# A change to a kernel

A Trainium2 kernel in Tile for eight cores. Each change is traced through the code before it is run; then its result is given, and at the end why.

## The inputs

From the reference program:

~~~python
kernel_name = 'mk_sandwich_d1_jaxref_r4_b2c2d7'
_drawn_inputs = setup_float32
def setup_float32(seed: int=0):
    np.random.seed(seed)
    _w = jnp.asarray
    def _L0_attn_setup():
        import jax, jax.numpy as jnp
        import numpy as np
        import math
        B, T, D = (4, 1024, 512)
        H = 16
        HD = D // H
        L = 64
        K_TOP = 4
        key = jax.random.key(0)
        ks = jax.random.split(key, 10)
        lim = 1.0 / math.sqrt(D)
        u = lambda k, shape: jax.random.uniform(k, shape, jnp.float32, -lim, lim)
        return {'hidden_states': jax.random.normal(ks[0], (B, T, D), jnp.float32), 'Wq': u(ks[1], (D, D)), 'bq': u(ks[2], (D,)), 'Wk': u(ks[3], (D, D)), 'bk': u(ks[4], (D,)), 'Wv': u(ks[5], (D, D)), 'bv': u(ks[6], (D,)), 'Wo': u(ks[7], (D, D)), 'bo': u(ks[8], (D,)), 'latent_keys': jax.random.normal(ks[9], (L, D), jnp.float32) * 0.1}
    _L0_attn_in = _L0_attn_setup()
    def _L0_ffn_setup():
        import jax, jax.numpy as jnp
        import numpy as np
        D_MODEL = 512
        D_EXPERT = 2048
        EPS = 1e-08
        def ternary_quant(w):
            scale = jnp.mean(jnp.abs(w)) + EPS
            q = jnp.clip(jnp.round(w / scale), -1.0, 1.0) * scale
            return w + jax.lax.stop_gradient(q - w)
        key = jax.random.key(0)
        k_x, k_up, k_gate, k_down = jax.random.split(key, 4)
        std_in = 1.0 / np.sqrt(D_MODEL)
        std_exp = 1.0 / np.sqrt(D_EXPERT)
        return {'x': jax.random.normal(k_x, (4, 512, D_MODEL), dtype=jnp.float32), 'W_up': jax.random.normal(k_up, (D_EXPERT, D_MODEL), dtype=jnp.float32) * std_in, 'W_gate': jax.random.normal(k_gate, (D_EXPERT, D_MODEL), dtype=jnp.float32) * std_in, 'W_down': jax.random.normal(k_down, (D_MODEL, D_EXPERT), dtype=jnp.float32) * std_exp}
    _L0_ffn_in = _L0_ffn_setup()
    _d = {'L0_attn_hidden_states': _L0_attn_in['hidden_states'], 'L0_attn_Wq': _L0_attn_in['Wq'], 'L0_attn_bq': _L0_attn_in['bq'], 'L0_attn_Wk': _L0_attn_in['Wk'], 'L0_attn_bk': _L0_attn_in['bk'], 'L0_attn_Wv': _L0_attn_in['Wv'], 'L0_attn_bv': _L0_attn_in['bv'], 'L0_attn_Wo': _L0_attn_in['Wo'], 'L0_attn_bo': _L0_attn_in['bo'], 'L0_attn_latent_keys': _L0_attn_in['latent_keys'], 'L0_ffn_W_up': _L0_ffn_in['W_up'], 'L0_ffn_W_gate': _L0_ffn_in['W_gate'], 'L0_ffn_W_down': _L0_ffn_in['W_down']}
    _x0 = _d['L0_attn_hidden_states']
    _d['L0_attn_hidden_states'] = jax.random.normal(jax.random.fold_in(jax.random.key(0), 1), (2, 2048, 512), dtype=_x0.dtype)
    del _x0
    return _d
def setup_float32(seed=0):
    import zlib
    import numpy as np
    out = dict(_drawn_inputs(seed))
    spreads = {}
    factors = {'L0_attn_bq': 3.303}
    for name, (base, spread) in spreads.items():
        noise = np.random.default_rng([zlib.crc32(name.encode()), seed]).standard_normal(out[name].shape)
        drawn = base * np.exp(spread * noise) if base else spread * noise
        out[name] = jnp.asarray(drawn.astype(out[name].dtype))
    for name, factor in factors.items():
        out[name] = (out[name] * factor).astype(out[name].dtype)
    return out
def setup_inputs():
    return {k: jnp.asarray(v).astype(jnp.bfloat16) for k, v in setup_float32(0).items()}
~~~

## The kernel

This version passes the check below.

~~~python
from concourse import mybir
from concourse.masks import make_identity
A = mybir.AluOpType
AF = mybir.ActivationFunctionType
ET = mybir.EngineType
BF = mybir.dt.bfloat16
F32 = mybir.dt.float32
X = mybir.AxisListType.X
SCALE = 32.0 ** -0.5
ALL = [list(range(8))]
NT = 4
PEC = 0.066
VERBOSE = True
FILL = False
WARM_TO = 12.0
def input_shard_spec():
    s = ("core_a", "core_b", "hbm")
    return {
        "L0_attn_hidden_states": (None, s, None),
        "L0_ffn_W_up": (s, None),
        "L0_ffn_W_gate": (s, None),
        "L0_ffn_W_down": (None, s),
    }
class Buf:
    def __init__(self, name, shape, dt, tag=None, bufs=1, space="sb"):
        self.name, self.shape, self.dt, self.tag, self.bufs, self.space = name, shape, dt, tag, bufs, space
        self.tile, self.users, self.left, self.free_at = None, 0, 0, 0.0
    def __getitem__(self, k):
        return self.tile[k]
class Node:
    __slots__ = ("engs", "fn", "reads", "writes", "prio", "deps", "succ", "nd", "ready", "idx", "eng", "start", "end",
                 "allocs", "bufs", "tail", "floor", "tab", "cols")
class Graph:
    LAT = 0.16
    def __init__(self):
        self.nodes, self.lastw, self.readers = [], {}, {}
    def add(self, engs, fn, reads=(), writes=(), prio=0, tail=None, floor=0.0, tab=None, cols=0):
        n = Node()
        n.engs, n.fn, n.prio, n.idx = engs, fn, prio, len(self.nodes)
        n.reads, n.writes, n.tail, n.floor, n.tab, n.cols = reads, writes, tail, floor, tab, cols
        deps = set()
        for k in reads:
            if k in self.lastw:
                deps.add(self.lastw[k])
        for k in writes:
            if k in self.lastw:
                deps.add(self.lastw[k])
            deps.update(self.readers.get(k, ()))
        deps.discard(n)
        for k in reads:
            self.readers.setdefault(k, []).append(n)
        for k in writes:
            self.lastw[k] = n
            self.readers[k] = []
        n.deps, n.succ, n.nd, n.ready = deps, [], len(deps), floor
        for d in deps:
            d.succ.append(n)
        n.bufs = {(k[0] if isinstance(k, tuple) else k) for k in (*reads, *writes)}
        n.bufs = [b for b in n.bufs if isinstance(b, Buf) and b.tag]
        n.allocs = []
        for b in n.bufs:
            b.users += 1
        self.nodes.append(n)
        return n
    TICK, WARM, FAST, COLD = 3.41, 3060, 0.066, 0.1067
    def pe_cost(self, s, cols, ticks):
        c = 0.0
        while cols > 0:
            k = int((s + c) // self.TICK)
            per = (self.FAST if ticks.get(k - 1, 0) >= self.WARM else self.COLD) / 128
            room = (k + 1) * self.TICK - (s + c) + 1e-6
            take = min(cols, room / per)
            cols -= take
            c += take * per
        return c
    def pe_book(self, s, cols, ticks):
        while cols > 0:
            k = int(s // self.TICK)
            per = (self.FAST if ticks.get(k - 1, 0) >= self.WARM else self.COLD) / 128
            room = (k + 1) * self.TICK - s + 1e-6
            take = min(cols, room / per)
            ticks[k] = ticks.get(k, 0) + take
            cols -= take
            s += take * per
    def schedule(self, filler=None, warm_from=0.0, warm_to=0.0):
        free, slots, held, ticks, tab = {}, {}, set(), {}, None
        for n in self.nodes:
            for b in n.bufs:
                b.left = b.users
                slots.setdefault(b.tag, [0.0] * b.bufs)
        pending = [n for n in self.nodes if n.nd == 0]
        order = []
        while pending:
            best = None
            for n in pending:
                need = {}
                r = n.ready
                ok = True
                for b in n.bufs:
                    if b not in held:
                        need[b.tag] = need.get(b.tag, 0) + 1
                for tag, c in need.items():
                    fs = sorted(slots[tag])
                    if len(fs) < c:
                        ok = False
                        break
                    r = max(r, fs[c - 1])
                if not ok:
                    continue
                mine = None
                for e, c in n.engs.items():
                    p = n.prio[0 if e == "PE" else 1] if isinstance(n.prio, tuple) else n.prio
                    s = max(r, free.get(e, 0.0))
                    if e == "ACT" and n.tab and n.tab != tab:
                        s = max(r, free.get(e, 0.0) + 1.3)
                    if e == "PE":
                        c = self.pe_cost(s, n.cols, ticks)
                    if mine is None or s + c < mine[0][2]:
                        mine = ((s, p, s + c, n.idx), n, e, s, c)
                if best is None or self.better(mine[0], best[0]):
                    best = mine
            assert best is not None, "schedule is stuck: " + str([n.idx for n in pending])
            _, n, e, s, c = best
            if e == "PE":
                f0 = max(free.get(e, 0.0), warm_from)
                gap = min(s, warm_to) - f0 - 0.1
                if filler is not None and gap > 0.1:
                    per = self.pe_cost(f0, 128, ticks)
                    k = int(gap / per)
                    if k:
                        f = Node()
                        f.idx, f.eng, f.start, f.end, f.bufs = n.idx, "PE", f0, f0 + k * per, []
                        f.fn = lambda e, k=k: filler(k)
                        self.pe_book(f0, 128 * k, ticks)
                        order.append(f)
                c = self.pe_cost(s, n.cols, ticks)
                self.pe_book(s, n.cols, ticks)
            if e == "ACT" and n.tab:
                tab = n.tab
            n.eng, n.start, n.end = e, s, s + c
            free[e] = n.end
            pending.remove(n)
            order.append(n)
            vis = n.end + (n.tail if n.tail is not None else self.LAT + (0.06 if e == "PE" else 0.0))
            for b in n.bufs:
                if b not in held:
                    held.add(b)
                    slots[b.tag].remove(min(slots[b.tag]))
                b.free_at = max(b.free_at, vis)
                b.left -= 1
                if b.left == 0:
                    slots[b.tag].append(b.free_at)
            for m in n.succ:
                lat = 0.0 if (m.engs.keys() == {"PE"} and e == "PE") else vis - n.end
                m.ready = max(m.ready, n.end + lat)
                m.nd -= 1
                if m.nd == 0:
                    pending.append(m)
        return sorted(order, key=lambda n: (n.start, n.idx))
    @staticmethod
    def better(a, b):
        if a[0] < b[0] - 0.02:
            return True
        if a[0] > b[0] + 0.02:
            return False
        return a[1:] < b[1:]
def kernel(tc, ins, outs):
    nc = tc.nc
    out = outs[0] if isinstance(outs, (list, tuple)) else outs
    x_in = ins["L0_attn_hidden_states"]
    mm = nc.tensor.matmul
    ENG = {"DVE": nc.vector, "ACT": nc.scalar, "POOL": nc.gpsimd}
    g = Graph()
    consts = []
    def const(name, shape, dt):
        b = Buf(name, shape, dt)
        consts.append(b)
        return b
    def work(name, shape, dt, bufs=2, tag=None):
        return Buf(name, shape, dt, tag=tag or name, bufs=bufs)
    def bank(name, tag, bufs, dt=F32):
        return Buf(name, [128, 512] if dt == F32 else [128, 1024], dt, tag=tag, bufs=bufs, space="ps")
    xt = const("xt", [128, NT, 512], BF)
    wraw = const("wraw", [128, 3, 1024], BF)
    awt = const("awt", [128, 3, 4, 512], BF)
    aw = [const(f"aw{i}", [128, 4, 512], BF) for i in range(3)]
    lat = const("lat", [128, 512], BF)
    bqp = const("bqp", [128, 512], BF)
    bop = const("bop", [128, 512], BF)
    bo1 = const("bo1", [1, 512], BF)
    bvc = const("bvc", [128, 4], BF)
    small = const("small", [128, 3], F32)
    smallall = const("smallall", [128, 8, 3], F32)
    qs = [const(f"qs{i}", [128, 1024], BF) for i in range(3)]
    wT = const("wT", [128, 3, 1024], BF)
    wall = [const(f"wall{i}", [128, 8, 1024], BF) for i in range(3)]
    gath = [const(f"gath{i}", [128, 8, 512], BF) for i in range(NT)]
    y_out = [const(f"yo{i}", [128, 512], BF) for i in range(NT)]
    x1s = [const(f"x1_{i}", [128, 512], BF) for i in range(NT)]
    x2T = [const(f"x2T{i}", [128, 4, 128], BF) for i in range(NT)]
    ident = const("ident", [128, 128], BF)
    onesf = const("onesf", [128, 128], F32)
    onesb = const("onesb", [128, 128], BF)
    mhalf = const("mhalf", [128, 1], F32)
    lbd = const("lbd", [128, 4, 4, 64], BF)
    lv = const("lv", [128, 8, 128], BF)
    sc = const("sc", [128, 3], F32)
    c192 = const("c192", [128, 1], F32)
    inv = const("inv", [128, 3], F32)
    epsc = const("epsc", [128, 1], F32)
    def evac(dst, src, reads, writes, prio, cols, bf):
        def fn(e):
            d, s = dst(), src()
            if e == "ACT":
                nc.scalar.copy(d, s)
            else:
                nc.vector.tensor_copy(d, s)
        per = cols / 0.96e3 * (0.5 if bf else 1.0)
        g.add({"ACT": 0.05 + cols / 1.2e3, "DVE": 0.065 + per}, fn, reads, writes, prio)
    def dve(cost, fn, reads, writes, prio):
        g.add({"DVE": cost}, lambda e: fn(), reads, writes, prio)
    def act(cost, fn, reads, writes, prio, tab=None):
        g.add({"ACT": cost}, lambda e: fn(), reads, writes, prio, tab=tab)
    def pool(cost, fn, reads, writes, prio):
        g.add({"POOL": cost}, lambda e: fn(), reads, writes, prio)
    def pe(cols, fn, reads, writes, prio):
        g.add({"PE": cols / 128 * PEC}, lambda e: fn(), reads, writes, prio, cols=cols)
    nload = [0]
    def load(nbytes, fn, writes):
        nload[0] += 1
        g.add({"DMA": max(0.38, nbytes / 330e3)}, lambda e: fn(), (), writes, -100 + nload[0], tail=1.0, floor=1.2)
    def load_x(t):
        b, h = divmod(t, 2)
        load(131072, lambda: nc.sync.dma_start(out=xt[:, t, :], in_=x_in[b, h * 128:(h + 1) * 128, :]), [(xt, t)])
    def load_aw(i, lo, hi):
        nm = ("L0_attn_Wq", "L0_attn_Wv", "L0_attn_Wo")[i]
        load(131072 * (hi - lo), lambda: nc.sync.dma_start(
            out=aw[i][:, lo:hi, :], in_=ins[nm].rearrange("(t p) d -> p t d", p=128)[:, lo:hi, :]),
            [(aw[i], o) for o in range(lo, hi)])
    def load_w(i):
        nm = ("L0_ffn_W_up", "L0_ffn_W_gate", "L0_ffn_W_down")[i]
        t = 4 if i == 2 else 2
        load(262144, lambda: nc.sync.dma_start(out=wraw[:, i, :].rearrange("p (t d) -> p t d", t=t),
                                               in_=ins[nm].rearrange("(t p) d -> p t d", p=128)), [(wraw, i)])
    def load_lat(hf):
        load(65536, lambda: nc.sync.dma_start(out=lat[hf * 64:(hf + 1) * 64, :], in_=ins["L0_attn_latent_keys"][:, :]),
             [(lat, hf)])
    load_x(0)
    load_w(0)
    load_w(1)
    load_w(2)
    load_aw(0, 0, 2)
    load_aw(0, 2, 4)
    load_lat(0)
    load_x(1)
    load(1024, lambda: nc.sync.dma_start(out=bqp[0:1, :], in_=ins["L0_attn_bq"].rearrange("(o d) -> o d", o=1)), [(bqp, "r")])
    load_aw(1, 0, 4)
    load_lat(1)
    load_aw(2, 0, 4)
    load(1024, lambda: nc.sync.dma_start(out=bo1[:], in_=ins["L0_attn_bo"].rearrange("(o d) -> o d", o=1)), [bo1])
    load(1024, lambda: nc.sync.dma_start(out=bvc[:], in_=ins["L0_attn_bv"].rearrange("(t p) -> p t", p=128)), [bvc])
    load_x(2)
    load_x(3)
    def aw_transposes(i, prio):
        for oo in range(2):
            ps = bank(f"psw{i}{oo}", "ug", 3, BF)
            def fn(o2, oo=oo, ps=ps):
                o = oo * 2 + o2
                for k in range(4):
                    nc.tensor.transpose(ps[:, k * 256 + o2 * 128:k * 256 + o2 * 128 + 128],
                                        aw[i][:, o, k * 128:(k + 1) * 128], ident[:])
            for o2 in range(2):
                pe(512, lambda o2=o2, fn=fn: fn(o2), [(aw[i], oo * 2 + o2), ident], [(ps, o2)], prio)
            evac(lambda oo=oo: awt[:, i, :, oo * 256:oo * 256 + 256],
                 lambda ps=ps: ps[:].rearrange("p (k d) -> p k d", k=4),
                 [(ps, 0), (ps, 1)], [(awt, i, oo)], prio, 1024, True)
    AWT = lambda i: [(awt, i, 0), (awt, i, 1)]
    def latents(prio):
        ps = bank("pslat", "ug", 3, BF)
        def fn():
            for k in range(4):
                nc.tensor.transpose(ps[:, k * 64:(k + 1) * 64], lat[0:64, k * 128:(k + 1) * 128], ident[0:64, 0:64])
        pe(512, fn, [(lat, 0), ident], [ps], prio)
        for j in range(4):
            dve(0.2, lambda j=j: nc.vector.tensor_copy(
                lbd[32 * j:32 * j + 32, :, j, :], ps[32 * j:32 * j + 32, 0:256].rearrange("p (g l) -> p g l", g=4)),
                [ps, (lbd, "z")], [(lbd, j)], prio)
        for p in range(2):
            for q in range(2):
                pool(0.23, lambda p=p, q=q: nc.gpsimd.tensor_copy(
                    lv[64 * p:64 * p + 64, q::2, (2 * q + p) * 32:(2 * q + p + 1) * 32],
                    lat[64 * p:64 * p + 64, :].rearrange("l (m j d) -> l m j d", m=4, j=4)[:, :, 2 * q + p, :]),
                    [(lat, p), (lv, "z")], [(lv, p, q)], prio + 1)
    LBD = [(lbd, j) for j in range(4)]
    LV = [(lv, p, q) for p in range(2) for q in range(2)]
    def bias_row(prio):
        ps = bank("psbias", "ug", 3)
        def fn():
            for k in range(4):
                mm(ps[0:1, :], bvc[:, k:k + 1], awt[:, 2, k, :], start=(k == 0), stop=(k == 3))
        pe(2600, fn, AWT(2) + [bvc], [ps], prio)
        dve(0.6, lambda: nc.vector.tensor_tensor(bop[0:1, :], ps[0:1, :], bo1[:], A.add), [ps, bo1, (bop, "z")], [(bop, "r")], prio)
    def ffn_weights(cc, prio):
        def bcast(i):
            cc.remote_dma_broadcast_einops(wall[i][:], qs[i][:], remote_sem=cc.sems[1 + i], repeat="R p f -> S p R f")
            cc.wait_inc(cc.sems[1 + i], 16, acquire=[wall[i][:]])
        def bsmall():
            cc.remote_dma_broadcast_einops(smallall[:], small[:], remote_sem=cc.sems[0], repeat="R p f -> S p R f")
            cc.wait_inc(cc.sems[0], 16, acquire=[smallall[:]])
        for i in range(3):
            def fn(e, i=i):
                if e == "ACT":
                    nc.scalar.activation(qs[i][:], wraw[:, i, :], AF.Abs, accum_out=small[:, i:i + 1])
                else:
                    nc.vector.tensor_reduce(small[:, i:i + 1], wraw[:, i, :], X, A.add, apply_absolute_value=True)
            g.add({"ACT": 1.04} if i != 1 else {"DVE": 1.135}, fn, [(wraw, i)], [(small, i), qs[i]], -2)
        g.add({"POOL": 0.06}, lambda e: bsmall(), [(small, 0), (small, 1), (small, 2)], [smallall], -2, tail=4.3)
        for i in range(3):
            ps = bank(f"pswf{i}", "ug", 3, BF)
            def tr(h, i=i, ps=ps):
                for j in range(4 * h, 4 * h + 4):
                    if i < 2:
                        m, k = divmod(j, 4)
                        src = wraw[:, m, i * 512 + k * 128:i * 512 + (k + 1) * 128]
                    else:
                        et, dt_ = divmod(j, 4)
                        src = wraw[:, 2, dt_ * 256 + et * 128:dt_ * 256 + (et + 1) * 128]
                    nc.tensor.transpose(ps[:, j * 128:(j + 1) * 128], src, ident[:])
            for h in range(2):
                pe(512, lambda h=h, tr=tr: tr(h), [(wraw, h if i < 2 else 2), ident], [(ps, h)], prio)
            evac(lambda i=i: wT[:, i, :], lambda ps=ps: ps[:], [(ps, 0), (ps, 1)], [(wT, i, 0), (wT, i, 1)], prio, 1024, True)
        pss = bank("pss", "mm", 2)
        pe(400, lambda: mm(pss[:, 0:24], onesf[:], smallall[:].rearrange("p r f -> p (r f)"), start=True, stop=True),
           [smallall, onesf], [pss], -2)
        def fsc():
            nc.vector.tensor_reduce(sc[:], pss[:, 0:24].rearrange("p (r f) -> p f r", r=8), X, A.add)
        dve(0.1, fsc, [pss], [sc], -2)
        dve(0.07, lambda: nc.vector.tensor_scalar(sc[:], sc[:], 2.0 ** -20, 1e-8, A.mult, A.add), [sc], [sc], -2)
        dve(0.09, lambda: nc.vector.reciprocal(inv[:], sc[:]), [sc], [inv], -2)
        for i in range(3):
            for h in range(2):
                m = h if i < 2 else 2
                lo, hi = h * 512, (h + 1) * 512
                c1 = lambda i=i, lo=lo, hi=hi: wT[:, i, lo:hi]
                def fq1(e, c1=c1, m=m):
                    if e == "ACT":
                        nc.scalar.activation(c1(), c1(), AF.Identity, scale=inv[:, m:m + 1], bias=c192[:])
                    else:
                        nc.vector.tensor_scalar(c1(), c1(), inv[:, m:m + 1], 192.0, A.mult, A.add)
                g.add({"ACT": 0.66, "DVE": 0.26}, fq1, [(wT, i, h), inv, c192], [(wT, i, h)], -2)
                dve(0.2, lambda c1=c1: nc.vector.tensor_scalar(c1(), c1(), 191.0, 193.0, A.max, A.min),
                    [(wT, i, h)], [(wT, i, h)], -2)
                def fq3(e, c1=c1, i=i, lo=lo, hi=hi):
                    ENG[e].tensor_scalar(qs[i][:, lo:hi], c1(), 192.0, None, A.subtract)
                g.add({"DVE": 0.2, "POOL": 0.58}, fq3, [(wT, i, h)], [(qs[i], h), qs[i]], -2)
            g.add({"POOL": 0.06}, lambda e, i=i: bcast(i), [(qs[i], 0), (qs[i], 1)], [(qs[i], "sent")], -2, tail=0.5)
            g.add({"DMA": 5.83}, lambda e: None, [(qs[i], "sent")], [wall[i]], -2, tail=1.5)
        dve(0.07, lambda: nc.vector.tensor_tensor(epsc[:], inv[:, 1:2], inv[:, 2:3], A.mult), [inv], [epsc], 50)
        dve(0.07, lambda: nc.vector.tensor_tensor(epsc[:], epsc[:], epsc[:], A.mult), [epsc], [epsc], 50)
        dve(0.07, lambda: nc.vector.tensor_scalar(epsc[:], epsc[:], 1e-5, None, A.mult), [epsc], [epsc], 50)
    def stats(src, reads, tag, t, prio):
        st = work(f"{tag}st{t}", [128, 6], F32, tag=tag + "st")
        mv = work(f"{tag}mv{t}", [128, 2], F32, tag=tag + "mv")
        dve(0.6, lambda: nc.vector.bn_stats(st[:], src()), reads, [st], prio)
        dve(0.075, lambda: nc.vector.bn_aggr(mv[:], st[:]), [st], [mv], prio)
        return mv
    def rstd(mv, eps, er, tag, t, prio):
        ve = work(f"{tag}ve{t}", [128, 1], F32, tag=tag + "ve")
        r = work(f"{tag}r{t}", [128, 1], F32, tag=tag + "r")
        dve(0.07, lambda: nc.vector.tensor_scalar(ve[:], mv[:, 1:2], eps(), None, A.add), [mv] + er, [ve], prio)
        pool(0.505, lambda: nc.gpsimd.tensor_tensor(r[:], ve[:], mhalf[:], A.pow), [ve, mhalf], [r], prio)
        return r
    def norm(src, reads, tag, t, prio):
        mv = stats(src, reads, tag, t, prio)
        r = rstd(mv, lambda: 1e-5, [], tag, t, prio)
        xn = work(f"{tag}xn{t}", [128, 512], BF, tag=tag + "xn")
        dve(0.32, lambda: nc.vector.tensor_scalar(xn[:], src(), mv[:, 0:1], r[:], A.subtract, A.mult), reads + [mv, r], [xn], prio)
        return xn
    def transpose_in(xn, xT, tag, t, prio):
        ps = bank(f"pst{tag}{t}", "tr", 1, BF)
        def fn():
            for k in range(4):
                nc.tensor.transpose(ps[:, k * 128:(k + 1) * 128], xn[:, k * 128:(k + 1) * 128], ident[:])
        pe(512, fn, [xn, ident], [ps], prio)
        evac(lambda: xT[:].rearrange("p k t -> p (k t)"), lambda: ps[:, 0:512], [ps], [xT], prio, 512, True)
    def affine(ps, mv, r, add, add_key, dst, tag, t, prio):
        nmr = work(f"{tag}nmr{t}", [128, 1], F32, tag=tag + "nmr")
        dve(0.13, lambda: nc.vector.tensor_scalar(nmr[:], mv[:, 0:1], r[:], -1.0, A.mult, A.mult), [mv, r], [nmr], prio)
        yn = work(f"{tag}yn{t}", [128, 512], BF, tag=tag + "yn")
        act(0.66, lambda: nc.scalar.activation(yn[:], ps[:], AF.Identity, scale=r[:], bias=nmr[:]), [ps, r, nmr], [yn], prio)
        dve(0.335, lambda: nc.vector.tensor_tensor(dst[:], yn[:], add(), A.add), [yn, add_key], [dst], prio)
    def attn(t):
        P = (t, t + 10)
        xn = norm(lambda: xt[:, t, :], [(xt, t)], "a", t, P)
        xnT = work(f"xnT{t}", [128, 4, 128], BF, tag="xnT", bufs=3)
        transpose_in(xn, xnT, "a", t, P)
        psq = bank(f"psq{t}", "mm", 2)
        def fq(m):
            o = psq[:, m * 128:(m + 1) * 128]
            for k in range(4):
                mm(o, awt[:, 0, k, m * 128:(m + 1) * 128], xnT[:, k, :], start=(k == 0), stop=False)
            mm(o, bqp[:, m * 128:(m + 1) * 128], onesb[:], start=False, stop=True)
        for m in range(4):
            pe(640, lambda m=m: fq(m), [xnT, (awt, 0, m // 2), (bqp, "r"), (bqp, "z"), onesb], [(psq, m)], P)
        qT = work(f"qT{t}", [128, 4, 128], BF, tag="qT")
        evac(lambda: qT[:].rearrange("p m t -> p (m t)"), lambda: psq[:], [(psq, m) for m in range(4)], [qT], P, 512, False)
        lg = work(f"lg{t}", [128, 16, 64], F32, tag="lgs")
        m8 = work(f"m8{t}", [128, 16, 8], F32, tag="m8")
        d = work(f"d{t}", [128, 16, 64], F32, tag="d", bufs=1)
        e = work(f"e{t}", [128, 16, 64], BF, tag="e")
        for hf in range(2):
            hs = slice(8 * hf, 8 * hf + 8)
            pl = bank(f"pl{t}{hf}", "lg", 2)
            def fl(hf=hf, pl=pl):
                for j in range(2):
                    k = 2 * hf + j
                    mm(pl[:, j * 256:(j + 1) * 256], qT[:, k, :], lbd[:, k, :, :].rearrange("p j l -> p (j l)"), start=True, stop=True)
            pe(512, fl, [qT] + LBD, [pl], P)
            evac(lambda hs=hs: lg[:, hs, :].rearrange("p h l -> p (h l)"), lambda pl=pl: pl[:], [pl], [(lg, hf)], P, 512, False)
        for hf in range(2):
            hs = slice(8 * hf, 8 * hf + 8)
            def fmax(hf=hf, q=0):
                for h in range(8 * hf + 4 * q, 8 * hf + 4 * q + 4):
                    nc.vector.max(m8[:, h, :], lg[:, h, :])
            for q in range(2):
                dve(0.54, lambda fmax=fmax, q=q: fmax(q=q), [(lg, hf)], [(m8, hf, q)], P)
            MX = [(m8, hf, 0), (m8, hf, 1)]
            def fsub(en, hs=hs):
                ENG[en].tensor_tensor(d[:, hs, :], lg[:, hs, :], m8[:, hs, 0:1].broadcast_to([128, 8, 64]), A.subtract)
            g.add({"POOL": 0.99, "DVE": 0.6}, fsub, [(lg, hf)] + MX, [(d, hf)], P)
            act(0.52, lambda hs=hs: nc.scalar.activation(e[:, hs, :], d[:, hs, :], AF.Exp, scale=SCALE), [(d, hf)], [(e, hf)], P, "exp")
        M8 = [(m8, a, b) for a in range(2) for b in range(2)]
        d4 = work(f"d4{t}", [128, 16, 4], F32, tag="d4")
        e4 = work(f"e4{t}", [128, 16, 4], F32, tag="e4")
        s4 = work(f"s4{t}", [128, 16], F32, tag="s4")
        dve(0.135, lambda: nc.vector.tensor_tensor(d4[:], m8[:, :, 0:4], m8[:, :, 0:1].broadcast_to([128, 16, 4]), A.subtract), M8, [d4], P)
        act(0.15, lambda: nc.scalar.activation(e4[:], d4[:], AF.Exp, scale=SCALE), [d4], [e4], P, "exp")
        dve(0.135, lambda: nc.vector.tensor_reduce(s4[:], e4[:], X, A.add), [e4], [s4], P)
        dve(0.17, lambda: nc.vector.reciprocal(s4[:], s4[:]), [s4], [s4], P)
        mask = work(f"mask{t}", [128, 16, 64], BF, tag="mask")
        er = work(f"er{t}", [128, 16, 64], BF, tag="er")
        w = work(f"w{t}", [128, 16, 64], BF, tag="w")
        for hf in range(2):
            hs = slice(8 * hf, 8 * hf + 8)
            dve(0.6, lambda hs=hs: nc.vector.tensor_tensor(
                mask[:, hs, :], lg[:, hs, :], m8[:, hs, 3:4].broadcast_to([128, 8, 64]), A.is_ge),
                [(lg, hf), (m8, hf, 0), (m8, hf, 1)], [(mask, hf)], P)
            def fer(en, hs=hs):
                ENG[en].tensor_tensor(er[:, hs, :], e[:, hs, :], s4[:, hs].unsqueeze(2).broadcast_to([128, 8, 64]), A.mult)
            g.add({"POOL": 0.99, "DVE": 0.6}, fer, [(e, hf), s4], [(er, hf)], P)
            dve(0.335, lambda hs=hs: nc.vector.tensor_tensor(w[:, hs, :], er[:, hs, :], mask[:, hs, :], A.mult),
                [(er, hf), (mask, hf)], [(w, hf)], P)
        pst = bank(f"pswt{t}", "tr", 1, BF)
        wTt = work(f"wTt{t}", [128, 8, 128], BF, tag="wTt")
        wf = lambda: w[:].rearrange("p h l -> p (h l)")
        for hf in range(2):
            def ftr(hf=hf):
                for b in range(4 * hf, 4 * hf + 4):
                    nc.tensor.transpose(pst[:, b * 128:(b + 1) * 128], wf()[:, b * 128:(b + 1) * 128], ident[:])
            pe(512, ftr, [(w, hf), ident], [(pst, hf)], P)
        evac(lambda: wTt[:].rearrange("p b t -> p (b t)"), lambda: pst[:], [(pst, 0), (pst, 1)], [wTt], P, 1024, True)
        psa = bank(f"psa{t}", "mm", 2)
        def fv():
            for m in range(4):
                for k in range(4):
                    mm(psa[:, m * 128:(m + 1) * 128], awt[:, 1, k, m * 128:(m + 1) * 128], xnT[:, k, :],
                       start=(m == 0 and k == 0), stop=False, skip_group_check=True)
        pe(2048, fv, [xnT, (w, 1)] + AWT(1), [psa], P)
        def fw():
            for b in range(8):
                m = b // 2
                mm(psa[:, m * 128:(m + 1) * 128], lv[:, b, :], wTt[:, b, :], start=False, stop=(b == 7), skip_group_check=True)
        pe(1024, fw, [wTt, psa] + LV, [psa], P)
        aT = work(f"aT{t}", [128, 4, 128], BF, tag="aT")
        evac(lambda: aT[:].rearrange("p m t -> p (m t)"), lambda: psa[:], [psa], [aT], P, 512, False)
        pso = bank(f"pso{t}", "mm", 2)
        def fo():
            for k in range(4):
                mm(pso[:], aT[:, k, :], awt[:, 2, k, :], start=(k == 0), stop=False)
            mm(pso[:], onesb[:], bop[:], start=False, stop=True)
        pe(2560, fo, [aT, (bop, "r"), (bop, "z"), onesb] + AWT(2), [pso], P)
        mv = stats(lambda: pso[:], [pso], "o", t, P)
        r = rstd(mv, lambda: 1e-5, [], "o", t, P)
        affine(pso, mv, r, lambda: xt[:, t, :], (xt, t), x1s[t], "o", t, P)
        x2n = norm(lambda: x1s[t][:], [x1s[t]], "f", t, P)
        transpose_in(x2n, x2T[t], "f", t, P)
    def ffn(t, cc):
        P = (20 + t, t)
        hid = work(f"hid{t}", [128, 16, 128], BF, tag="hid")
        for gi in range(4):
            et, r0 = divmod(gi, 2)
            pu = bank(f"pu{t}{gi}", "ug", 3)
            pg = bank(f"pg{t}{gi}", "ug", 3)
            for m, ps in ((0, pu), (1, pg)):
                for j in range(4):
                    def f(m=m, ps=ps, j=j, et=et, r0=r0):
                        r = r0 * 4 + j
                        for k in range(4):
                            c = m * 512 + k * 128
                            mm(ps[:, j * 128:(j + 1) * 128], wall[et][:, r, c:c + 128], x2T[t][:, k, :],
                               start=(k == 0), stop=(k == 3))
                    pe(512, f, [x2T[t], wall[et]], [(ps, j)], P)
            sl = work(f"sl{t}{gi}", [128, 512], BF, tag="sl")
            act(0.57, lambda pu=pu, sl=sl: nc.scalar.activation(sl[:], pu[:], AF.Silu, scale=sc[:, 0:1]),
                [(pu, j) for j in range(4)] + [sc], [sl], P, "silu")
            dve(0.6, lambda pg=pg, sl=sl, gi=gi: nc.vector.tensor_tensor(
                hid[:, gi * 4:(gi + 1) * 4, :].rearrange("p j t -> p (j t)"), sl[:], pg[:], A.mult),
                [sl] + [(pg, j) for j in range(4)], [(hid, gi)], P)
        py = bank(f"py{t}", "mm", 2)
        for gi in range(4):
            def f(gi=gi):
                for i in range(gi * 4, gi * 4 + 4):
                    et, r = divmod(i, 8)
                    mm(py[:], hid[:, i, :], wall[2][:, r, et * 512:(et + 1) * 512], start=(i == 0), stop=(i == 15))
            pe(2048, f, [(hid, gi), wall[2]], [py], P)
        mv = stats(lambda: py[:], [py], "y", t, P)
        r = rstd(mv, lambda: epsc[:], [epsc], "y", t, P)
        affine(py, mv, r, lambda: x1s[t][:], x1s[t], y_out[t], "y", t, P)
        def send(e):
            cc.remote_dma_broadcast_einops(gath[t][:], y_out[t][:], remote_sem=cc.sems[4 + t], repeat="R p f -> S p R f")
            cc.wait_inc(cc.sems[4 + t], 16, acquire=[gath[t][:]])
        g.add({"POOL": 0.06}, send, [y_out[t]], [gath[t]], P, tail=6.0)
        def store(e):
            b, h = divmod(t, 2)
            dst = out[b, :, :].rearrange("(r i) d -> i r d", r=8)[h * 128:(h + 1) * 128, :, :]
            nc.sync.dma_start(out=dst, in_=gath[t][:])
        g.add({"SP": 0.1}, store, [gath[t]], [], P)
    pool(0.9, lambda: make_identity(nc, ident[:]), [], [ident], -5)
    pool(0.46, lambda: nc.gpsimd.memset(bqp[:], 0.0), [], [(bqp, "z")], -4)
    pool(0.88, lambda: nc.gpsimd.memset(lv[:], 0.0), [], [(lv, "z")], 5)
    pool(0.46, lambda: nc.gpsimd.memset(bop[:], 0.0), [], [(bop, "z")], 6)
    dve(0.14, lambda: nc.vector.memset(onesb[:], 1.0), [], [onesb], -4)
    dve(0.01, lambda: nc.vector.memset(mhalf[:], -0.5), [], [mhalf], -5)
    dve(0.54, lambda: nc.vector.memset(lbd[:], 0.0), [], [(lbd, "z")], -4)
    dve(0.01, lambda: nc.vector.memset(c192[:], 192.0), [], [c192], -5)
    dve(0.14, lambda: nc.vector.memset(onesf[:], 1.0), [], [onesf], -3)
    class Late:
        cc = None
        def __getattr__(self, k):
            return getattr(Late.cc, k)
    cc = Late()
    aw_transposes(0, -1)
    latents(-1)
    ffn_weights(cc, 0)
    aw_transposes(1, 0)
    aw_transposes(2, 1)
    bias_row(1)
    for t in range(NT):
        attn(t)
    for t in range(NT):
        ffn(t, cc)
    wb = {}
    def filler(k):
        if "t" not in wb:
            wb["t"] = wb["pool"].tile([128, 512], F32, name="warm", tag="tr", bufs=1)
        for _ in range(k):
            mm(wb["t"][:, 0:128], ident[:], ident[:], start=True, stop=True)
    order = g.schedule(filler if FILL else None, 2.0, WARM_TO)
    if VERBOSE:
        busy = {}
        for n in order:
            busy.setdefault(n.eng, []).append(n.end - n.start)
        print("model end", max(n.end for n in order), {k: round(sum(v), 1) for k, v in busy.items()})
    with (
        tc.sbuf_pool(name="const", bufs=1) as cp,
        tc.sbuf_pool(name="work", bufs=2) as wp,
        tc.psum_pool(name="ps", bufs=1) as pp,
    ):
        for b in consts:
            b.tile = cp.tile(b.shape, b.dt, name=b.name)
        with tc.collective(
            replica_groups=ALL,
            shared_outs=[smallall[:]] + [w[:] for w in wall] + [q[:] for q in gath],
            sems=4 + NT,
        ) as real, tc.manual_schedule(engines={ET.PE, ET.DVE, ET.Activation, ET.Pool, ET.SP}):
            Late.cc = real
            wb["pool"] = pp
            for n in order:
                for b in n.bufs:
                    if b.tile is None:
                        b.tile = (pp if b.space == "ps" else wp).tile(b.shape, b.dt, name=b.name, tag=b.tag, bufs=b.bufs)
                n.fn(n.eng)
~~~

## The check

Each version is built for the chip and then run in the instruction-level simulator with its race detector on. The run must end, and the outputs must be finite and agree with the reference within bounds. A version can fail by a data race, a semaphore race, a deadlock, NaN or inf, wrong values, a read of memory that it has not written, or a refusal by the build. The simulator fills memory that was never written with NaN and refuses most reads of bytes that still belong to an earlier tile. Tile gives a tile its slot at its first write; tiles of one tag take their slots in the order in which the code first writes them, while other ready work may be reordered; a deadlock over slots is found when the kernel is built. The race detector takes semaphore waits and drains, with what follows from them, as order. Queue order serves between TensorE's matmuls and transposes, except in the row-tile case below; on another engine it does not order a compute instruction's write after an earlier compute instruction's read, whatever the distance. It also counts as data races, when nothing orders them, two engines on one PSUM bank and 32-partition quadrant, reads included; two matmuls from different row tiles of one tiling mode into one bank and quadrant; and two Pool instructions in which different Q7 cores both read or both write the same 16 partitions, the cores being counted from each operand's start partition. A wait on an engine's compute instruction covers its earlier compute instructions. Most reads of SBUF or PSUM bytes last written under another tensor's name are refused, padding included.

## Change 1, to the kernel above

~~~diff
--- before.py
+++ after.py
@@ -189,8 +189,8 @@
     bop = const("bop", [128, 512], BF)
     bo1 = const("bo1", [1, 512], BF)
     bvc = const("bvc", [128, 4], BF)
-    small = const("small", [128, 3], F32)
-    smallall = const("smallall", [128, 8, 3], F32)
+    small = const("small", [128, 6], F32)
+    smallall = const("smallall", [128, 8, 6], F32)
     qs = [const(f"qs{i}", [128, 1024], BF) for i in range(3)]
     wT = const("wT", [128, 3, 1024], BF)
     wall = [const(f"wall{i}", [128, 8, 1024], BF) for i in range(3)]
@@ -206,6 +206,7 @@
     lv = const("lv", [128, 8, 128], BF)
     sc = const("sc", [128, 3], F32)
     c192 = const("c192", [128, 1], F32)
+    m192 = const("m192", [128, 1], F32)
     inv = const("inv", [128, 3], F32)
     epsc = const("epsc", [128, 1], F32)
     def evac(dst, src, reads, writes, prio, cols, bf):
@@ -226,25 +227,25 @@
     def pe(cols, fn, reads, writes, prio):
         g.add({"PE": cols / 128 * PEC}, lambda e: fn(), reads, writes, prio, cols=cols)
     nload = [0]
-    def load(nbytes, fn, writes):
+    def load(nbytes, fn, writes, after=()):
         nload[0] += 1
-        g.add({"DMA": max(0.38, nbytes / 330e3)}, lambda e: fn(), (), writes, -100 + nload[0], tail=1.0, floor=1.2)
-    def load_x(t):
+        g.add({"DMA": max(0.38, nbytes / 330e3)}, lambda e: fn(), after, writes, -100 + nload[0], tail=1.0, floor=1.2)
+    def load_x(t, after=()):
         b, h = divmod(t, 2)
-        load(131072, lambda: nc.sync.dma_start(out=xt[:, t, :], in_=x_in[b, h * 128:(h + 1) * 128, :]), [(xt, t)])
-    def load_aw(i, lo, hi):
+        load(131072, lambda: nc.sync.dma_start(out=xt[:, t, :], in_=x_in[b, h * 128:(h + 1) * 128, :]), [(xt, t)], after)
+    def load_aw(i, lo, hi, after=()):
         nm = ("L0_attn_Wq", "L0_attn_Wv", "L0_attn_Wo")[i]
         load(131072 * (hi - lo), lambda: nc.sync.dma_start(
             out=aw[i][:, lo:hi, :], in_=ins[nm].rearrange("(t p) d -> p t d", p=128)[:, lo:hi, :]),
-            [(aw[i], o) for o in range(lo, hi)])
+            [(aw[i], o) for o in range(lo, hi)], after)
     def load_w(i):
         nm = ("L0_ffn_W_up", "L0_ffn_W_gate", "L0_ffn_W_down")[i]
         t = 4 if i == 2 else 2
         load(262144, lambda: nc.sync.dma_start(out=wraw[:, i, :].rearrange("p (t d) -> p t d", t=t),
                                                in_=ins[nm].rearrange("(t p) d -> p t d", p=128)), [(wraw, i)])
-    def load_lat(hf):
+    def load_lat(hf, after=()):
         load(65536, lambda: nc.sync.dma_start(out=lat[hf * 64:(hf + 1) * 64, :], in_=ins["L0_attn_latent_keys"][:, :]),
-             [(lat, hf)])
+             [(lat, hf)], after)
     load_x(0)
     load_w(0)
     load_w(1)
@@ -254,13 +255,14 @@
     load_lat(0)
     load_x(1)
     load(1024, lambda: nc.sync.dma_start(out=bqp[0:1, :], in_=ins["L0_attn_bq"].rearrange("(o d) -> o d", o=1)), [(bqp, "r")])
-    load_aw(1, 0, 4)
-    load_lat(1)
-    load_aw(2, 0, 4)
-    load(1024, lambda: nc.sync.dma_start(out=bo1[:], in_=ins["L0_attn_bo"].rearrange("(o d) -> o d", o=1)), [bo1])
-    load(1024, lambda: nc.sync.dma_start(out=bvc[:], in_=ins["L0_attn_bv"].rearrange("(t p) -> p t", p=128)), [bvc])
-    load_x(2)
-    load_x(3)
+    def late_loads():
+        load_aw(1, 0, 4, SMALL)
+        load_lat(1, SMALL)
+        load_aw(2, 0, 4, SMALL)
+        load(1024, lambda: nc.sync.dma_start(out=bo1[:], in_=ins["L0_attn_bo"].rearrange("(o d) -> o d", o=1)), [bo1], SMALL)
+        load(1024, lambda: nc.sync.dma_start(out=bvc[:], in_=ins["L0_attn_bv"].rearrange("(t p) -> p t", p=128)), [bvc], SMALL)
+        load_x(2, SMALL)
+        load_x(3, SMALL)
     def aw_transposes(i, prio):
         for oo in range(2):
             ps = bank(f"psw{i}{oo}", "ug", 3, BF)
@@ -274,6 +276,7 @@
             evac(lambda oo=oo: awt[:, i, :, oo * 256:oo * 256 + 256],
                  lambda ps=ps: ps[:].rearrange("p (k d) -> p k d", k=4),
                  [(ps, 0), (ps, 1)], [(awt, i, oo)], prio, 1024, True)
+    SMALL = [(small, i, h) for i in range(3) for h in range(2)]
     AWT = lambda i: [(awt, i, 0), (awt, i, 1)]
     def latents(prio):
         ps = bank("pslat", "ug", 3, BF)
@@ -300,7 +303,7 @@
                 mm(ps[0:1, :], bvc[:, k:k + 1], awt[:, 2, k, :], start=(k == 0), stop=(k == 3))
         pe(2600, fn, AWT(2) + [bvc], [ps], prio)
         dve(0.6, lambda: nc.vector.tensor_tensor(bop[0:1, :], ps[0:1, :], bo1[:], A.add), [ps, bo1, (bop, "z")], [(bop, "r")], prio)
-    def ffn_weights(cc, prio):
+    def ffn_weights(cc, prio, then):
         def bcast(i):
             cc.remote_dma_broadcast_einops(wall[i][:], qs[i][:], remote_sem=cc.sems[1 + i], repeat="R p f -> S p R f")
             cc.wait_inc(cc.sems[1 + i], 16, acquire=[wall[i][:]])
@@ -308,13 +311,16 @@
             cc.remote_dma_broadcast_einops(smallall[:], small[:], remote_sem=cc.sems[0], repeat="R p f -> S p R f")
             cc.wait_inc(cc.sems[0], 16, acquire=[smallall[:]])
         for i in range(3):
-            def fn(e, i=i):
-                if e == "ACT":
-                    nc.scalar.activation(qs[i][:], wraw[:, i, :], AF.Abs, accum_out=small[:, i:i + 1])
-                else:
-                    nc.vector.tensor_reduce(small[:, i:i + 1], wraw[:, i, :], X, A.add, apply_absolute_value=True)
-            g.add({"ACT": 1.04} if i != 1 else {"DVE": 1.135}, fn, [(wraw, i)], [(small, i), qs[i]], -2)
-        g.add({"POOL": 0.06}, lambda e: bsmall(), [(small, 0), (small, 1), (small, 2)], [smallall], -2, tail=4.3)
+            for h in range(2):
+                def fn(e, i=i, h=h):
+                    col, src = small[:, h * 3 + i:h * 3 + i + 1], wraw[:, i, h * 512:(h + 1) * 512]
+                    if e == "ACT":
+                        nc.scalar.activation(y_out[3][:], src, AF.Abs, accum_out=col)
+                    else:
+                        nc.vector.tensor_reduce(col, src, X, A.add, apply_absolute_value=True)
+                g.add({"ACT": 0.62, "DVE": 0.6}, fn, [(wraw, i)], [(small, i, h)], -2)
+        then()
+        g.add({"POOL": 0.06}, lambda e: bsmall(), SMALL, [smallall], -2, tail=3.0)
         for i in range(3):
             ps = bank(f"pswf{i}", "ug", 3, BF)
             def tr(h, i=i, ps=ps):
@@ -330,12 +336,11 @@
                 pe(512, lambda h=h, tr=tr: tr(h), [(wraw, h if i < 2 else 2), ident], [(ps, h)], prio)
             evac(lambda i=i: wT[:, i, :], lambda ps=ps: ps[:], [(ps, 0), (ps, 1)], [(wT, i, 0), (wT, i, 1)], prio, 1024, True)
         pss = bank("pss", "mm", 2)
-        pe(400, lambda: mm(pss[:, 0:24], onesf[:], smallall[:].rearrange("p r f -> p (r f)"), start=True, stop=True),
-           [smallall, onesf], [pss], -2)
-        def fsc():
-            nc.vector.tensor_reduce(sc[:], pss[:, 0:24].rearrange("p (r f) -> p f r", r=8), X, A.add)
-        dve(0.1, fsc, [pss], [sc], -2)
-        dve(0.07, lambda: nc.vector.tensor_scalar(sc[:], sc[:], 2.0 ** -20, 1e-8, A.mult, A.add), [sc], [sc], -2)
+        def fsum():
+            for r in range(16):
+                mm(pss[:, 0:3], onesf[:], smallall[:].rearrange("p r (h f) -> p (r h) f", h=2)[:, r, :], start=(r == 0), stop=(r == 15))
+        pe(400, fsum, [smallall, onesf], [pss], -2)
+        dve(0.09, lambda: nc.vector.tensor_scalar(sc[:], pss[:, 0:3], 1e-8, None, A.add), [pss], [sc], -2)
         dve(0.09, lambda: nc.vector.reciprocal(inv[:], sc[:]), [sc], [inv], -2)
         for i in range(3):
             for h in range(2):
@@ -351,8 +356,11 @@
                 dve(0.2, lambda c1=c1: nc.vector.tensor_scalar(c1(), c1(), 191.0, 193.0, A.max, A.min),
                     [(wT, i, h)], [(wT, i, h)], -2)
                 def fq3(e, c1=c1, i=i, lo=lo, hi=hi):
-                    ENG[e].tensor_scalar(qs[i][:, lo:hi], c1(), 192.0, None, A.subtract)
-                g.add({"DVE": 0.2, "POOL": 0.58}, fq3, [(wT, i, h)], [(qs[i], h), qs[i]], -2)
+                    if e == "ACT":
+                        nc.scalar.activation(qs[i][:, lo:hi], c1(), AF.Identity, bias=m192[:])
+                    else:
+                        nc.vector.tensor_scalar(qs[i][:, lo:hi], c1(), 192.0, None, A.subtract)
+                g.add({"DVE": 0.2, "ACT": 0.57}, fq3, [(wT, i, h), m192], [(qs[i], h), qs[i]], -2)
             g.add({"POOL": 0.06}, lambda e, i=i: bcast(i), [(qs[i], 0), (qs[i], 1)], [(qs[i], "sent")], -2, tail=0.5)
             g.add({"DMA": 5.83}, lambda e: None, [(qs[i], "sent")], [wall[i]], -2, tail=1.5)
         dve(0.07, lambda: nc.vector.tensor_tensor(epsc[:], inv[:, 1:2], inv[:, 2:3], A.mult), [inv], [epsc], 50)
@@ -427,7 +435,7 @@
             MX = [(m8, hf, 0), (m8, hf, 1)]
             def fsub(en, hs=hs):
                 ENG[en].tensor_tensor(d[:, hs, :], lg[:, hs, :], m8[:, hs, 0:1].broadcast_to([128, 8, 64]), A.subtract)
-            g.add({"POOL": 0.99, "DVE": 0.6}, fsub, [(lg, hf)] + MX, [(d, hf)], P)
+            g.add({"POOL": 0.99}, fsub, [(lg, hf)] + MX, [(d, hf)], P)
             act(0.52, lambda hs=hs: nc.scalar.activation(e[:, hs, :], d[:, hs, :], AF.Exp, scale=SCALE), [(d, hf)], [(e, hf)], P, "exp")
         M8 = [(m8, a, b) for a in range(2) for b in range(2)]
         d4 = work(f"d4{t}", [128, 16, 4], F32, tag="d4")
@@ -533,15 +541,16 @@
     dve(0.01, lambda: nc.vector.memset(mhalf[:], -0.5), [], [mhalf], -5)
     dve(0.54, lambda: nc.vector.memset(lbd[:], 0.0), [], [(lbd, "z")], -4)
     dve(0.01, lambda: nc.vector.memset(c192[:], 192.0), [], [c192], -5)
-    dve(0.14, lambda: nc.vector.memset(onesf[:], 1.0), [], [onesf], -3)
+    dve(0.01, lambda: nc.vector.memset(m192[:], -192.0), [], [m192], -5)
+    dve(0.14, lambda: nc.vector.memset(onesf[:], 2.0 ** -20), [], [onesf], -3)
     class Late:
         cc = None
         def __getattr__(self, k):
             return getattr(Late.cc, k)
     cc = Late()
     aw_transposes(0, -1)
+    ffn_weights(cc, 0, late_loads)
     latents(-1)
-    ffn_weights(cc, 0)
     aw_transposes(1, 0)
     aw_transposes(2, 1)
     bias_row(1)
~~~

### Trace

1. The diff, hunk by hunk.
 - `small` goes from [128,3] to [128,6], and `smallall` from [128,8,3] to [128,8,6].
 - A new const `m192` [128,1] F32 appears.
 - `load`, `load_x`, `load_aw` and `load_lat` take `after`, used as graph reads.
 - Seven loads move into `late_loads()`, keyed on `SMALL`.
 - `SMALL` holds six keys.
 - `ffn_weights` takes `then`.
 - The absolute sums become six half-row nodes on ACT or DVE, with ACT scratch in `y_out[3]`.
 - `pss` is filled by 16 accumulating matmuls into columns 0:3, and the DVE reduce and 2^-20 scaling go.
 - `fq3` may run on ACT instead of POOL.
 - `fsub` is POOL only.
 - `onesf` becomes 2^-20, and `m192` is memset.
 - `ffn_weights` is called before `latents`.

2. Are all bytes of `small` written before the broadcast? The column is `h * 3 + i`: h=0 gives 0, 1, 2 and h=1 gives 3, 4, 5. That is all six, each from `wraw[:, i, h*512:(h+1)*512]`, so the two halves cover 1024 elements. `bsmall` reads `SMALL` in the graph, so it is emitted after all six, and Tile sees `small[:]` as its source. The semaphore is still `cc.sems[0]`, with `wait_inc(..., 16)`, and `repeat="R p f -> S p R f"` fits f=6 on both sides.

3. Is the ACT scratch `y_out[3]` safe? It is [128,512] BF and the source is [128,512], so shapes agree. The graph node does not list it, but it is a const tile with its own slot, and Tile derives dependencies from accesses. Up to six ACT activations may write it in turn. The later writer is `affine(py, ..., y_out[t])` on DVE for t=3, whose chain runs through `sc` and `wall`. Those descend from `SMALL`, so emission order is right and Tile puts the DVE write behind the ACT writes. No one reads the scratch value; `send` reads only the affine result, which covers the whole tile.

4. `qs` loses its early ACT writes. Is it read before being written? Its first writes are now `fq3` at lo:hi = 0:512 and 512:1024, and `bcast(i)` reads `(qs[i], 0)` and `(qs[i], 1)`. Both halves are written first.

5. Do the moved loads lose a graph edge? A node added before its writer would miss the dependency. `then()` runs after the six sum nodes, so `lastw` holds every key of `SMALL`. Consumers added later are `latents` (reads `(lat,1)`), `aw_transposes(1)` and `(2)`, `bias_row` (`bvc`, `bo1`) and `attn` (`(xt,2)`, `(xt,3)`). `aw_transposes(0)` runs earlier, but needs only `aw[0]`, loaded above. `latents` after `ffn_weights` is therefore necessary, and that is the order in the diff. `SMALL` is a closure name assigned in `kernel` before the call. On the chip these DMAs wait on nothing new.

6. Can the model get stuck or the slots deadlock? The late loads depend on sums that need only `wraw`, whose loads come early, so no cycle arises. For tag "ug" (3 banks), `psw1x` and `psw2x` take a bank only when their transpose is picked, after `aw[1]` or `aw[2]` arrived. Emission is sorted by start, and each successor starts at or after its predecessor's end. A tile is first written after the model freed a slot, so the releasing instructions precede it. Pool's collective waits come in one order on every core, and work needed before `bsmall` is earlier in that order.

7. The matmul view: `smallall[:].rearrange("p r (h f) -> p (r h) f", h=2)`. Strides are r: 6, h: 3, f: 1. Merging (r h) gives step 3, count 16. Row 0 covers elements 0:3, row 7 covers 21:24, row 15 covers 45:48 of 48. Each [128,3] slice holds i=0, 1, 2. The stationary `onesf` is [128,128] F32 and the output is `pss[:, 0:3]`, 12 bytes in one bank. Start is set at r=0 only: the PSUM page of the Trainium skill says that clears the bits and overwrites, and later matmuls add where the bit is set. All 16 write the same columns, so the accumulation is correct. These are TensorE writes of one row tile.

8. Values. Each core has 128 × 1024 elements per matrix, and 8 cores give 2^20. Multiplying by 2^-20 is exact, so `pss` holds the mean, and `tensor_scalar(sc, pss, 1e-8, None, A.add)` gives mean + 1e-8. VectorE may read one fp32 PSUM tensor. `onesf` has no other reader; the bias rows use `onesb`, still 1.0.

9. `fq3` on ACT: Identity with bias -192 and default scale. Inputs are bf16 191, 192 or 193 after the clamp and integer rounding at 192, so results are -1, 0 and 1 exactly. `m192` is memset by DVE at priority -5 and listed in the reads. One half on ACT and the other on DVE touch disjoint ranges of `qs[i]`, both awaited by the broadcast.

10. `fsub` on POOL only: `lg`, `m8` and `d` are SBUF fp32 starting at partition 0, so each Q7 core keeps its own 16 partitions. The only Pool operands starting at 64 are the `lv` copies. Their memset to `lv` is a Tile-tracked predecessor on the same tile; their `lat` reads of 0:64 and 64:128 do not overlap.

11. Is there still SBUF space? Big consts per partition: `xt` 4096, `wraw` 6144, `awt` 12288, `aw` 12288, four 1024 rows 4096, `qs` 6144, `wT` 6144, `wall` 49152, `gath` 32768, `yo`, `x1` and `x2T` 12288, `ident`, `onesf` and `onesb` 1024, `lbd` and `lv` 4096: 150528. Small ones padded to 32 bytes: `bvc` 32, `small` 32, `smallall` 192, six [128,1] or [128,3] tiles 192: 448.
 Work: `xnT` 3072, two xn tags 4096, `qT` 2048, `lgs` 8192, `m8` 1024, `d` 4096, `e` 4096, `d4`/`e4`/`s4` 1152, `mask`/`er`/`w` 12288, `wTt` 4096, `aT` 2048, two yn tags 4096, `hid` 8192, `sl` 2048, statistics tiles 1152: 61696.
 The sum is 212672 against about 208 KiB. It fits, but only just. Growth is 96 for `smallall` and 32 for `m192`; `small` stays within its 32. The earlier version used 212544. Any further reserve by the builder is not printed, so this margin is a residual risk.

12. Weighing. Every new name has a writer before its first read, the sums and scale agree, and the schedule stays acyclic. The riskiest new access is the shared scratch `y_out[3]`, closed by its being a tracked const tile whose later full write by `affine` descends from `SMALL`. The next risk is the thin space margin. The forecast is that the version passes.

Verdict before the run: it passes the check (chance of passing: 82 in 100).

### Result

The version passed the check.

## Why change 1 passed

A near version read memory that it had not written, or went out of bounds:

~~~text
concourse.bass_interp.WorkerFailure: Worker process crashed during simulation: 1 (exit code 1), 2 (exit code 1), 3 (exit code 1), 4 (exit code 1), 5 (exit code 1), 6 (exit code 1), 7 (exit code 1)
Worker 1 raised RuntimeError: Attempt to read data for sbuf tensor lat_109 (id: 12) accessed memory that's uninitialized
(The other workers' errors are in this exception's `raised`, and on stderr.)
~~~

From that version to this one:

~~~diff
--- before.py
+++ after.py
@@ -304,5 +304,5 @@
         pe(2600, fn, AWT(2) + [bvc], [ps], prio)
         dve(0.6, lambda: nc.vector.tensor_tensor(bop[0:1, :], ps[0:1, :], bo1[:], A.add), [ps, bo1, (bop, "z")], [(bop, "r")], prio)
-    def ffn_weights(cc, prio):
+    def ffn_weights(cc, prio, then):
         def bcast(i):
             cc.remote_dma_broadcast_einops(wall[i][:], qs[i][:], remote_sem=cc.sems[1 + i], repeat="R p f -> S p R f")
@@ -320,4 +320,5 @@
                         nc.vector.tensor_reduce(col, src, X, A.add, apply_absolute_value=True)
                 g.add({"ACT": 0.62, "DVE": 0.6}, fn, [(wraw, i)], [(small, i, h)], -2)
+        then()
         g.add({"POOL": 0.06}, lambda e: bsmall(), SMALL, [smallall], -2, tail=3.0)
         for i in range(3):
@@ -549,7 +550,6 @@
     cc = Late()
     aw_transposes(0, -1)
+    ffn_weights(cc, 0, late_loads)
     latents(-1)
-    ffn_weights(cc, 0)
-    late_loads()
     aw_transposes(1, 0)
     aw_transposes(2, 1)
~~~

The change could most easily have broken in the moved loads. `Graph.add` makes a read depend on its writer only `if k in self.lastw`, so a consumer added before its load gets no edge. The load then becomes a write after that reader, and the code emits it later.

`load_lat(1, SMALL)` is the sensitive one, because `latents` has Pool copies that read `(lat, p)`, and p=1 needs the second half. The line that keeps it right is `ffn_weights(cc, 0, late_loads)` placed before `latents(-1)`. `then()` follows the six sum nodes, so the keys in `SMALL` already have writers and `(lat, 1)` has one before `latents` asks for it.

The near version called `latents(-1)` first and `late_loads()` after `ffn_weights(cc, 0)`. Its message says that a read of `lat_109` met uninitialized memory. The message does not name the instruction. By the code it is an `lv` copy of `lat[64:128]`: only `latents` reads `lat`, and `load_lat(0)`, which fills the other half, was added early in both versions. The ordering rule comes from the code and the unwritten read from the message. Execution on a chip was not run.

The trace in hindsight. The forecast was right. Step 5 decided it: it asked whether a node added before its writer would miss the dependency, and closed that with the order of `ffn_weights` and `latents`. Step 6 is false where it speaks of Pool's collective waits: `cc.wait_inc` as called here executes nothing and holds no engine, and this core's later accesses of the buffers in `acquire=` wait for the count. Its conclusion that nothing gets stuck stands. The recount of step 11 agrees: 150528 + 448 + 61696 = 212672 bytes, just under about 208 KiB, and 128 bytes more than the earlier 212544. The doubt left there, an unprinted reserve by the builder, is settled for this build, since the version was built and passed. The shared scratch `y_out[3]`, named as the riskiest access, brought no failure in this run.

To carry over. When loads in a hand-built dependency graph are moved later, check for every key they write that each reader is added to the graph after them, since a reader added first is given no edge to its load.
